# Third result table for the last scattered expert, a packed last chunk for the on-chip combine, and a re-split of the final loads, adds and stores over the queues

A Trainium2 kernel in raw Bass, reviewed for correctness before it was run.

## The reference

~~~python
import numpy as np
import jax
import jax.numpy as jnp
def _softmax(x, axis=-1):
    return jax.nn.softmax(x, axis=axis)
def _gelu(x):
    return jax.nn.gelu(x, approximate=True)
def _silu(x):
    return jax.nn.silu(x)
def _sigmoid(x):
    return jax.nn.sigmoid(x)
def _layernorm(x, axis=-1, eps=1e-05):
    m = jnp.mean(x, axis=axis, keepdims=True)
    v = jnp.var(x, axis=axis, keepdims=True)
    return (x - m) / jnp.sqrt(v + eps)
def _scatter_add(tgt, idx, src, axis=0):
    return tgt.at[idx].add(src)
def _segment_sum(src, seg, n):
    return jax.ops.segment_sum(src, seg, n)
kernel_name = 'mk_flamingo_gated_d1_seqx_r8_79acd5'
def setup_inputs(seed: int=0):
    np.random.seed(seed)
    _w = jnp.asarray
    def _rec_inputs():
        import jax
        import jax.numpy as jnp
        _rk = jax.random.key(seed)
        x = -0.0002928 + 1 * jax.random.normal(jax.random.fold_in(_rk, 1), (2, 512, 128), jnp.float32)
        _lenS = 512 - jax.random.randint(jax.random.fold_in(_rk, 7), (2,), 0, max(1, 512 // 4) + 1, jnp.int32)
        _lenS2 = 154 - jax.random.randint(jax.random.fold_in(_rk, 8), (2,), 0, max(1, 154 // 4) + 1, jnp.int32)
        _ctx_1024P = jax.random.normal(jax.random.fold_in(_rk, 11), (2, 16, 128), jnp.float32)
        _ctx_1024c = jax.random.dirichlet(jax.random.fold_in(_rk, 511), 0.3 * jnp.ones((16,), jnp.float32), (2, 154))
        _ctx_1024t = jnp.einsum('bsk,bkd->bsd', _ctx_1024c, _ctx_1024P)
        _ctx_1024t = _ctx_1024t * jax.lax.rsqrt(jnp.mean(jnp.square(_ctx_1024t)) + 1e-12) * 0.953939
        ctx_1024 = -1.39393e-06 + 0.999914 * (_ctx_1024t + 0.3 * jax.random.normal(jax.random.fold_in(_rk, 611), (2, 154, 128), jnp.float32))
        _g = jax.random.normal(jax.random.fold_in(_rk, 9001), (2, 1), jnp.float32)
        _g = jnp.sign(_g) * jnp.maximum(jnp.abs(_g), 1.0) + (_g == 0) * 1.0
        g_xattn = _g[0]
        g_ffn = _g[1]
        return (x, ctx_1024, g_xattn, g_ffn)
    x, ctx_1024, g_xattn, g_ffn = _rec_inputs()
    def _L0_xattn_setup():
        import jax, jax.numpy as jnp
        import numpy as np
        EMBED_DIM = 128
        NUM_HEADS = 16
        HEAD_DIM = EMBED_DIM // NUM_HEADS
        key = jax.random.key(seed)
        ks = jax.random.split(key, 7)
        B, S, E = (2, 256, EMBED_DIM)
        scale = 1.0 / np.sqrt(E)
        return {'query': jax.random.normal(ks[0], (B, S, E), dtype=jnp.float32), 'key': jax.random.normal(ks[1], (B, S, E), dtype=jnp.float32), 'value': jax.random.normal(ks[2], (B, S, E), dtype=jnp.float32), 'Wq': jax.random.normal(ks[3], (E, E), dtype=jnp.float32) * scale, 'Wk': jax.random.normal(ks[4], (E, E), dtype=jnp.float32) * scale, 'Wv': jax.random.normal(ks[5], (E, E), dtype=jnp.float32) * scale, 'Wo': jax.random.normal(ks[6], (E, E), dtype=jnp.float32) * scale}
    _L0_xattn_all = _L0_xattn_setup()
    _L0_xattn_in = {k: v for k, v in _L0_xattn_all.items() if k in ('Wq', 'Wk', 'Wv', 'Wo')}
    del _L0_xattn_all
    def _L0_ffn_setup():
        import jax, jax.numpy as jnp
        import numpy as np
        DIM = 128
        N_EXPERTS = 8
        TOPK = 2
        CAPACITY_FACTOR = 1.25
        B, S = (2, 256)
        def _moe(x, Wr, W1, b1, W2, b2):
            Bsz, Sl, D = x.shape
            E = Wr.shape[1]
            T = Bsz * Sl
            capacity = max(1, int(T * CAPACITY_FACTOR / E))
            xt = x.reshape(T, D)
            probs_full = jax.nn.softmax(xt @ Wr, axis=-1)
            topv, topi = jax.lax.top_k(probs_full, TOPK)
            topv = topv / jnp.sum(topv, axis=-1, keepdims=True)
            onehot = jax.nn.one_hot(topi, E, dtype=x.dtype)
            rank = jnp.cumsum(onehot, axis=0)
            keep = (rank <= capacity).astype(x.dtype) * onehot
            w = jnp.einsum('tk,tke->te', topv, keep)
            h = jax.nn.gelu(jnp.einsum('td,edf->etf', xt, W1) + b1[:, None, :], approximate=False)
            y = jnp.einsum('etf,efd->etd', h, W2) + b2[:, None, :]
            out = jnp.einsum('te,etd->td', w, y)
            return out.reshape(Bsz, Sl, D)
        key = jax.random.key(seed)
        ks = jax.random.split(key, 6)
        D, E, F = (DIM, N_EXPERTS, 4 * DIM)
        x = jax.random.normal(ks[0], (B, S, D), dtype=jnp.float32)
        Wr = jax.random.normal(ks[1], (D, E), dtype=jnp.float32) * (1.0 / np.sqrt(D))
        W1 = jax.random.normal(ks[2], (E, D, F), dtype=jnp.float32) * (1.0 / np.sqrt(D))
        b1 = jnp.zeros((E, F), dtype=jnp.float32)
        W2 = jax.random.normal(ks[3], (E, F, D), dtype=jnp.float32) * (1.0 / np.sqrt(F))
        b2 = jnp.zeros((E, D), dtype=jnp.float32)
        return {'x': x, 'Wr': Wr, 'W1': W1, 'b1': b1, 'W2': W2, 'b2': b2}
    _L0_ffn_all = _L0_ffn_setup()
    _L0_ffn_in = {k: v for k, v in _L0_ffn_all.items() if k in ('Wr', 'W1', 'b1', 'W2', 'b2')}
    del _L0_ffn_all
    return {'x': x, 'ctx_1024': ctx_1024, 'g_xattn': g_xattn, 'g_ffn': g_ffn, 'L0_xattn_Wq': _L0_xattn_in['Wq'], 'L0_xattn_Wk': _L0_xattn_in['Wk'], 'L0_xattn_Wv': _L0_xattn_in['Wv'], 'L0_xattn_Wo': _L0_xattn_in['Wo'], 'L0_ffn_Wr': _L0_ffn_in['Wr'], 'L0_ffn_W1': _L0_ffn_in['W1'], 'L0_ffn_b1': _L0_ffn_in['b1'], 'L0_ffn_W2': _L0_ffn_in['W2'], 'L0_ffn_b2': _L0_ffn_in['b2']}
def reference(x, ctx_1024, g_xattn, g_ffn, L0_xattn_Wq, L0_xattn_Wk, L0_xattn_Wv, L0_xattn_Wo, L0_ffn_Wr, L0_ffn_W1, L0_ffn_b1, L0_ffn_W2, L0_ffn_b2):
    import jax
    import jax.numpy as jnp
    def _L0_xattn_ref(query, key, value, Wq, Wk, Wv, Wo):
        import jax, jax.numpy as jnp
        import numpy as np
        EMBED_DIM = 128
        NUM_HEADS = 16
        HEAD_DIM = EMBED_DIM // NUM_HEADS
        B, Sq, E = query.shape
        Sk = key.shape[1]
        H, D = (NUM_HEADS, HEAD_DIM)
        def split_heads(x, S):
            return x.reshape(B, S, H, D).transpose(0, 2, 1, 3)
        Q = split_heads(query @ Wq.T, Sq)
        K = split_heads(key @ Wk.T, Sk)
        V = split_heads(value @ Wv.T, Sk)
        scores = jnp.einsum('bhqd,bhkd->bhqk', Q, K) / jnp.sqrt(jnp.float32(D))
        causal = jnp.tril(jnp.ones((Sq, Sk), dtype=bool))
        scores = jnp.where(causal[None, None, :, :], scores, -jnp.inf)
        attn = jax.nn.softmax(scores, axis=-1)
        attn = jnp.nan_to_num(attn, nan=0.0)
        out = jnp.einsum('bhqk,bhkd->bhqd', attn, V)
        out = out.transpose(0, 2, 1, 3).reshape(B, Sq, E)
        return out @ Wo.T
    def _L0_ffn_ref(x, Wr, W1, b1, W2, b2):
        import jax, jax.numpy as jnp
        import numpy as np
        DIM = 128
        N_EXPERTS = 8
        TOPK = 2
        CAPACITY_FACTOR = 1.25
        B, S = (2, 256)
        def _moe(x, Wr, W1, b1, W2, b2):
            Bsz, Sl, D = x.shape
            E = Wr.shape[1]
            T = Bsz * Sl
            capacity = max(1, int(T * CAPACITY_FACTOR / E))
            xt = x.reshape(T, D)
            probs_full = jax.nn.softmax(xt @ Wr, axis=-1)
            topv, topi = jax.lax.top_k(probs_full, TOPK)
            topv = topv / jnp.sum(topv, axis=-1, keepdims=True)
            onehot = jax.nn.one_hot(topi, E, dtype=x.dtype)
            rank = jnp.cumsum(onehot, axis=0)
            keep = (rank <= capacity).astype(x.dtype) * onehot
            w = jnp.einsum('tk,tke->te', topv, keep)
            h = jax.nn.gelu(jnp.einsum('td,edf->etf', xt, W1) + b1[:, None, :], approximate=False)
            y = jnp.einsum('etf,efd->etd', h, W2) + b2[:, None, :]
            out = jnp.einsum('te,etd->td', w, y)
            return out.reshape(Bsz, Sl, D)
        return _moe(x, Wr, W1, b1, W2, b2)
    x = x + jnp.tanh(g_xattn[0]) * _L0_xattn_ref(_layernorm(x, axis=-1), ctx_1024, ctx_1024, L0_xattn_Wq, L0_xattn_Wk, L0_xattn_Wv, L0_xattn_Wo)
    x = x + jnp.tanh(g_ffn[0]) * _L0_ffn_ref(_layernorm(x, axis=-1), L0_ffn_Wr, L0_ffn_W1, L0_ffn_b1, L0_ffn_W2, L0_ffn_b2)
    return x
_drawn_inputs = setup_inputs
def setup_inputs(seed=0):
    import zlib
    import numpy as np
    out = dict(_drawn_inputs(seed))
    spreads = {'L0_ffn_b1': (0.0, 0.1), 'L0_ffn_b2': (0.0, 0.1)}
    factors = {}
    for name, (base, spread) in spreads.items():
        noise = np.random.default_rng([zlib.crc32(name.encode()), seed]).standard_normal(out[name].shape)
        drawn = base * np.exp(spread * noise) if base else spread * noise
        out[name] = jnp.asarray(drawn.astype(out[name].dtype))
    for name, factor in factors.items():
        out[name] = (out[name] * factor).astype(out[name].dtype)
    return out
~~~

## The kernel before

This version passed the check below.

Parts that the change does not touch are left out, as marked.

~~~python
from contextlib import ExitStack
import concourse.bass as bass
from concourse import mybir
F32 = mybir.dt.float32
F32R = mybir.dt.float32r
BF16 = mybir.dt.bfloat16
F16 = mybir.dt.float16
U32 = mybir.dt.uint32
ALU = mybir.AluOpType
ACT = mybir.ActivationFunctionType
AX = mybir.AxisListType
P = 128
B, S, D = 2, 512, 128
C = 154
H, HD = 16, 8
T = B * S
NT = T // P
QT = S // P
C1 = C - P
CP = P + 32
Q1 = S - P
E, F = 8, 512
FC = F // P
TOPK = 2
CAP = max(1, int(T * 1.25 / E))
SLOTS = TOPK * CAP
ST = -(-SLOTS // P)
STORED = E - 2
PLACES = (E * SLOTS // P + 1) * P
LAST = SLOTS - (ST - 1) * P
ROW = 132
SCALE = float(HD) ** -0.5
NEG = -1e30
EPS = 1e-5
FAR = 8192.0
NG = 4 * B
VW = 32
ONES_AT = (2 * HD, HD + 1)
SPLIT_FIRST = 4
ON_CHIP = 2
PRODUCTS = ((0, 0), (0, 1), (1, 0))
def groups_of_heads(qt):
    if qt == 0:
        return [(4 * n, 4, P) for n in range(4)]
    return [(0, 3, C), (3, 3, C), (6, 3, C), (9, 3, C), (12, 2, C), (14, 2, C)]
def build(nc, x, ctxT, gx, gf, wqT, wkT, wvT, woT, wr, w1, b1T, w2, b2T, out):
    with ExitStack() as stack:
        def sb(name, shape, dt=F32):
            return stack.enter_context(nc.sbuf_tensor(name, shape, dt))
        def psum(name, shape, dt=F32):
            return stack.enter_context(nc.psum_tensor(name, shape, dt))
        def sem(name):
            return stack.enter_context(nc.semaphore(name))
        slots = nc.dram_tensor("slots", (PLACES, ROW), F32, kind="Internal").ap()
        results = nc.dram_tensor("results", (TOPK * T, D), F32, kind="Internal").ap()
        X = sb("X", [P, NT, D])
        CT = sb("CT", [P, B, P + 4 * 32])
        WQ, WK, WV = (sb(n, [P, D]) for n in ("WQ", "WK", "WV"))
        wo_out = sb("wo_out", [P, D + E])
        WO = wo_out[:, 0:D]
        WOR = wo_out[:, D:D + E]
        WR = sb("WR", [P, E])
        W1 = sb("W1", [P, 2, F])
        B1 = sb("B1", [P, E, FC])
        W2 = sb("W2", [P, 2, FC, D])
        B2 = sb("B2", [P, E])
        G = sb("G", [P, 2])
# ... lines 68 to 127 left out
        WOT = wo_wr[:, 0:D]
        WRC = wo_wr[:, D:D + E]
# ... lines 130 to 153 left out
        def sel(e, t):
            return sel_first[:, e, t, :] if t < QT else sel_last[:, e, t - QT, :]
        xsT = q_all[:, 0:2 * 2 * SLOTS].rearrange("p (t w s) -> p t w s", t=2, w=2)
        hT = late[:, 0:2 * FC * SLOTS].rearrange("p (t c s) -> p t c s", t=2, c=FC)
        hT_part = shared[:, 0:2 * 2 * FC * SLOTS].rearrange("p (t w c s) -> p t w c s", t=2, w=2, c=FC)
        w1_part = w1_all[:, :].rearrange("p (e w f) -> p e w f", e=E, w=2)
        w2_low = sb("w2_low", [P, SPLIT_FIRST, 2, FC, D], F32R)
        w2_high = q_pack_all[:, 0:(E - SPLIT_FIRST) * 2 * FC * D].rearrange(
            "p (e w c d) -> p e w c d", e=E - SPLIT_FIRST, w=2, c=FC)
        choice_rows = xn_all[:, :].rearrange("p (k n d) -> p k n d", k=TOPK, n=NT)
        token_row = W1[:, :, :].rearrange("p n f -> p (n f)")
        y_last = W2[:, :, :, :].rearrange("p n c d -> p (n c d)")[:, 0:2 * ST * D].rearrange(
            "p (e n d) -> p e n d", e=2, n=ST)
        sumT = late[:, 0:2 * QT * P].rearrange("p (h q) -> p h q", h=2)
        fin = X
        def pick(e, n):
            return w1_all[:, 2 * F * n:2 * F * n + T] if e == STORED else w2_low[:, n].rearrange("p w c d -> p (w c d)")
        y_part = [pick(e, ST)[:, 0:2 * ST * D].rearrange("p (w n d) -> p w n d", w=2, n=ST)
                  for e in range(STORED, E)]
        def gathered(e):
            return ((sc1, av)[e] if e < ON_CHIP else turn[e % 2])[:, 0:SLOTS]
        def w1_whole(e):
            return W1[:, e % 2] if e < SPLIT_FIRST else w_late[:, e - SPLIT_FIRST, 0]
        def w2_whole(e):
            return W2[:, e % 2] if e < SPLIT_FIRST else w_late[:, e - SPLIT_FIRST, 1].rearrange(
# ... lines 179 to 221 left out
        xs_in = [sem(f"xs_in{e}") for e in range(E)]
        xsT_high = sem("xsT_high")
        xsT_ps, xsT_ready = sem("xsT_ps"), sem("xsT_ready")
        h_ps, h_ready, h_split, h_high = sem("h_ps"), sem("h_ready"), sem("h_split"), sem("h_high")
        yT_ps, yT_ready, y_ps, y_ready = sem("yT_ps"), sem("yT_ready"), sem("y_ps"), sem("y_ready")
        back = [sem(f"back{n}") for n in range(2)]
        token_ready, pick_ready, y_split = sem("token_ready"), sem("pick_ready"), sem("y_split")
        sum_ps, sum_copied, sum_turned = sem("sum_ps"), sem("sum_copied"), sem("sum_turned")
        padded, weights_ready, index_ready = sem("padded"), sem("weights_ready"), sem("index_ready")
        choice_in = [[sem(f"choice_in{k}{h}") for h in range(2)] for k in range(TOPK)]
        fin_ready, stored = sem("fin_ready"), sem("stored")
        x_d = x.rearrange("(n p) d -> p n d", p=P)
        out_d = out.rearrange("(n p) d -> p n d", p=P)
        res_d = results.rearrange("(g p n) d -> p g n d", g=TOPK, p=P)
        NPIECES = 4
        blocks = ((0, QT), (QT, NT))
        HALVES = ((QT, QT + 2), (QT + 2, NT))
        ROUTER = {2: "weights", 3: 0}
        EARLY = 5
        maxima_todo = [(b, qt, *h) for b in range(B) for i in range(4) for qt in range(QT)
                       for h in groups_of_heads(qt) if h[0] // 4 == i]
        shares = (7, 8, 6, 6, 6, 5, 5, 1)
        maxima_first = maxima_todo[:shares[0]]
        FIRST_HEADS = 6
# ... lines 246 to 252 left out
        def _(sp):
            sp.dma_start(X[:, 0:QT, :], x_d[:, 0:QT, :]).then_inc(x_in[0], 16)
            sp.dma_start(CT[:, :, 0:C], ctxT[:, :, 0:C]).then_inc(ctx_in, 16)
            sp.dma_start(CT[:, :, C:CP], ctxT[:, :, 0:CP - C]).then_inc(ctx_in, 16)
            sp.dma_start(X[:, QT:NT, :], x_d[:, QT:NT, :]).then_inc(x_in[1], 16)
            sp.dma_start(WV[:, :], wvT).then_inc(wv_in, 16)
            sp.wait_ge(zero_ready, 1)
            sp.dma_start(slots.rearrange("(p n) r -> p n r", p=P),
                         slot0[:, :].unsqueeze(1).to_broadcast([P, PLACES // P, ROW])).then_inc(laid, 16)
            def clear_table(g):
                sp.dma_start(res_d[:, g], zeros[:, :].unsqueeze(1).to_broadcast([P, NT, D])).then_inc(laid, 16)
            for g in range(TOPK):
                clear_table(g)
            sp.dma_start(G[:, 0:1], gx.partition_broadcast(P)).then_inc(small_in, 16)
            sp.dma_start(G[:, 1:2], gf.partition_broadcast(P)).then_inc(small_in, 16)
            sp.dma_start(WR[:, :], wr).then_inc(small_in, 16)
            sp.dma_start(B1[:, :, :], b1T).then_inc(small_in, 16)
            sp.dma_start(WO[:, :], woT).then_inc(wo_in, 16)
            sp.dma_start(B2[:, :], b2T).then_inc(wo_in, 16)
            for e in range(E):
                if 2 <= e < SPLIT_FIRST:
                    sp.wait_ge(w_split, e - 1)
                if e == SPLIT_FIRST:
                    sp.wait_ge(pv_done, NG - 1)
                if e == SPLIT_FIRST + 2:
                    sp.wait_ge(pv_done, NG)
                sp.dma_start(w1_whole(e), w1[e]).then_inc(w_in[e], 16)
                sp.dma_start(w2_whole(e), w2[e].rearrange("(c p) d -> p c d", p=P)).then_inc(w_in[e], 16)
            sp.wait_ge(sent, 16 * NT * TOPK)
            sp.wait_ge(xsT_ps, ON_CHIP)
            for e in (ON_CHIP, *range(ON_CHIP), *range(ON_CHIP + 1, E)):
                r = slice(0, ROW) if e >= ON_CHIP else slice(D, ROW)
                sp.dma_start(xs[:, e, :, r], slots[e * SLOTS:e * SLOTS + ST * P, r].rearrange(
                    "(n p) r -> p n r", p=P)).then_inc(xs_in[e], 16)
            for n in range(2):
                sp.wait_ge(back[n], 16 * ST * STORED // 2)
            for k in range(TOPK):
                sp.dma_start(choice_rows[:, k, 0:QT], res_d[:, k, 0:QT]).then_inc(choice_in[k][0], 16)
            n = NT // NPIECES
            for c in range(NPIECES):
                sp.wait_ge(fin_ready, c + 1)
                sp.dma_start(out_d[:, n * c:n * c + n, :], fin[:, n * c:n * c + n, :]).then_inc(stored, 16)
            sp.wait_ge(stored, 16 * NPIECES)
        @block.gpsimd
        def _(pool):
            steps = [0]
            def step(ins):
                steps[0] += 1
                ins.then_inc(pool_step, 1)
# ... lines 302 to 325 left out
            def root(tiles, n):
                pool.wait_ge(var_ready, n)
                nc.gpsimd.tensor_tensor(rstd[:, slice(*tiles)], mean_var[:, slice(*tiles), 1],
                                        half[:, slice(*tiles)], ALU.pow).then_inc(rstd_ready, 1)
            step(pool.memset(mask_q[:, :, :], 0.0))
            pool.affine_select(out=mask_q[:, :, :], in_=mask_q[:, :, :], compare_op=ALU.is_ge, fill=NEG,
# ... lines 332 to 382 left out
            pool.iota(place_no[:, :, :], pattern=[[SLOTS, ON_CHIP], [1, SLOTS]], base=0, channel_multiplier=0,
                      allow_small_or_imprecise_dtypes=True)
            pool.memset(rows[:, :, D:ROW], 0.0)
            pool.memset(chosen_first[:, 0:1], 1.0)
            step(pool.memset(chosen_first[:, 1:ST], 0.0))
            step(pool.memset(chosen_first[0:CAP - P, 1:2], 1.0))
            pool.memset(table_row[:, :, 0:1], 0.0)
            step(pool.memset(table_row[:, :, 1:ST], float(T)))
            step(pool.memset(table_row[0:CAP - P, :, 1:2], 0.0))
            pool.iota(rows[:, :, D], pattern=[[1, NT]], base=0, channel_multiplier=NT,
                      allow_small_or_imprecise_dtypes=True).then_inc(consts3, 1)
            def split_weights(n):
                e = n // 2
                pool.wait_ge(w_in[e], 32)
                w, part = ((w1_whole(e), w1_part[:, e]), (w2_whole(e), w2_part(e)))[n % 2]
                step(pool.tensor_copy(part[:, 0], w))
                last = pool.tensor_tensor(part[:, 1], w, part[:, 0], ALU.subtract)
                if n % 2:
                    last.then_inc(w_split, 1)
# ... lines 402 to 406 left out
            def send(k, t, choices=range(TOPK)):
                pool.wait_ge(slot_ready, k + 1)
                pool.wait_ge(ediff_ready, k + 1)
                pool.wait_ge(rows_ready, 1 if k == 0 else 2 + t - QT)
                for c in (TOPK * t + n for n in choices):
                    nc.gpsimd.indirect_dma_start(
                        out=slots, out_offset=bass.IndirectOffsetOnAxis(ap=slot_of[:, c:c + 1], axis=0),
                        in_=rows[:, t, :], in_offset=None,
                        bounds_check=E * SLOTS - 1, oob_is_err=False).then_inc(sent, 16)
            for g in range(NG):
                if g == NG - 1:
                    root(blocks[0], 3)
                later_keys(g)
                if g < SPLIT_FIRST:
                    split_weights(2 * g)
                    split_weights(2 * g + 1)
                if g == SPLIT_FIRST:
                    pool.wait_ge(pool_step, steps[0])
                    pool.iota(token_row, pattern=[[1, NT], [NT, P]], base=0, channel_multiplier=0,
                              allow_small_or_imprecise_dtypes=True).then_inc(token_ready, 1)
            pool.wait_ge(laid, 16 * (1 + TOPK))
            pool.wait_ge(consts3, 2)
            for t in range(QT - 1):
                send(0, t)
            send(0, QT - 1, range(TOPK - 1))
            root(blocks[1], 4)
            send(0, QT - 1, range(TOPK - 1, TOPK))
            for t in range(QT, NT):
                send(1, t)
            for e in range(STORED):
                pool.wait_ge(index_ready, 1 if e <= ON_CHIP else 2)
                pool.wait_ge(y_ready, e + 1)
                for n in range(ST):
                    m = P if n < ST - 1 else LAST
                    nc.gpsimd.indirect_dma_start(
                        out=results, out_offset=bass.IndirectOffsetOnAxis(ap=result_of[0:m, e, n:n + 1], axis=0),
                        in_=y[0:m, e % 2, n, :], in_offset=None,
                        bounds_check=TOPK * T - 1, oob_is_err=False).then_inc(back[e % 2], 16)
        @block.tensor
        def _(pe):
            uses, full = [0], [0]
            occupied = [None, None]
            def bank(reader=None):
                n = uses[0] % 2
                uses[0] += 1
                if occupied[n]:
                    pe.wait_ge(*occupied[n])
                if reader is None:
                    full[0] += 1
                    reader = (turn_free, full[0])
# ... lines 457 to 542 left out
            def last_scores(g):
# ... lines 544 to 548 left out
                pe.matmul(sc1[:, 0:32], identb[:, :], mask_k1[:, :], start=False, stop=True,
                          skip_group_check=True).then_inc(sc_full, 1)
            def values(g):
                b, i = divmod(g, 4)
# ... lines 553 to 561 left out
            def last_values(g):
                b, i = divmod(g, 4)
                at = 4 * VW * i - HD * (i % 2)
                pe.matmul(av[:, P:S], v1[:, b].rearrange("p i j d -> p (i j d)")[:, at:at + 4 * VW], p1[:, g % 2, :],
                          start=False, stop=True, skip_group_check=True).then_inc(pv_done, 1)
            def fold_parts(pair):
                pe.wait_ge(oT_ready, pair + 1)
# ... lines 569 to 630 left out
            def given_logits(b, ps):
# ... lines 632 to 634 left out
                return mm
            def router(part):
                ps = bank()
                if part == "weights":
# ... lines 639 to 743 left out
            def gather_on_chip(e, k):
# ... lines 745 to 749 left out
                for part, ready in enumerate((rows_high, rows_split)):
                    for t in range(*blocks[k]):
                        pe.wait_ge(ready, 1 if k == 0 else 2 + (t - QT) // 2)
                        mm = pe.matmul(ps, rows_part[:, part, t, :], sel(e, t), start=(t == part == 0),
                                       stop=(t == NT - 1 and part == 1), skip_group_check=True)
# ... lines 755 to 769 left out
            def gather(e):
# ... lines 771 to 779 left out
                mm.then_inc(xsT_ps, 1)
            def up(e, finished=None, then_gather=None):
                if e < SPLIT_FIRST:
                    pe.wait_ge(w_split, e + 1)
# ... lines 784 to 788 left out
                for c in range(FC):
# ... lines 790 to 797 left out
                    if finished is not None and c == FC - 2:
                        turn_results(finished)
            def down(e, chunks=range(FC)):
                ps = (sc1, av)[e % 2][:, 0:SLOTS]
                if e >= 2:
                    pe.wait_ge(y_ready, e - 1)
                for c in chunks:
                    if c % 2 == 0:
# ... lines 806 to 826 left out
            down(1)
            gather(ON_CHIP)
            turn_results(1)
            for e in range(ON_CHIP, E):
                if ON_CHIP < e < E - 1:
                    gather(e + 1)
                up(e, e - 2 if e >= ON_CHIP + 2 else None, ON_CHIP + 1 if e == ON_CHIP else None)
                if e > ON_CHIP:
                    down(e - 1)
            def pick_results(e, h):
                pe.wait_ge(y_split, e - STORED + 1)
                for n in range(ST):
                    pe.wait_ge(pick_ready, ST * (e - STORED) + n + 1)
                    for part in range(2):
                        mm = pe.matmul(turn[h][:, :], y_part[e - STORED][:, part, n, :],
                                       pick(e, n)[:, h * QT * P:(h + 1) * QT * P],
                                       start=(e == STORED and n == part == 0),
                                       stop=(e == E - 1 and n == ST - 1 and part == 1), skip_group_check=True)
                if e == E - 1:
                    mm.then_inc(sum_ps, 1)
            def turn_sums(h):
                pe.wait_ge(h_ready, FC * E)
                pe.wait_ge(sum_copied, h + 1)
                for n in range(QT):
                    mm = pe.transpose(sc[:, h, n * P:n * P + P], sumT[:, h, n * P:n * P + P], identf[:, :])
                mm.then_inc(sum_turned, 1)
            turn_results(E - 2)
            down(E - 1)
            pick_results(E - 2, 0)
            turn_results(E - 1)
            pick_results(E - 2, 1)
            for h in range(2):
                pick_results(E - 1, h)
            for h in range(2):
                turn_sums(h)
        @block.scalar
        def _(act):
            act.dma_start(WK[:, :], wkT).then_inc(wk_in, 16)
            act.dma_start(WQ[:, :], wqT).then_inc(wq_in, 16)
            def clear(dst, n):
                return act.activation(dst, zeros[:, :].unsqueeze(1).to_broadcast([P, n, D]), ACT.Copy)
            act.wait_ge(zero_ready, 1)
            clear(v_all[:, :], 2 * B * H * VW // D).then_inc(zeroed, 1)
            clear(top[:, :, :, :].rearrange("p t h d -> p (t h d)"), QT * H * 4 * HD // D).then_inc(zeroed, 1)
            act.wait_ge(kv_ps, 1)
            act.activation(kT[:, :, :], sc1[:, 0:B * CP], ACT.Copy).then_inc(kT_ready, 1)
            def turned_rows(b):
                act.wait_ge(xnT_ps, b + 1)
                act.activation(xnT[:, b, :], sc[:, b, :], ACT.Copy).then_inc(xnT_ready, 1)
            def high_queries(b):
                act.wait_ge(q_ps, b + 1)
                act.activation(qT[:, 0, b, :], (sc[:, 2, :], sc1[:, :])[b], ACT.Copy).then_inc(q_high, 1)
            turned_rows(0)
            high_queries(0)
# ... lines 881 to 885 left out
            def place_values():
                act.wait_ge(kv_ps, 2)
                act.wait_ge(zeroed, 1)
                act.activation(v0[:, :, :, 0:HD],
                               av[:, 0:B * D].rearrange("p (b h d) -> p b h d", b=B, h=H),
                               ACT.Copy).then_inc(v_ready, 1)
                for j in range(4):
                    q = slice(32 * j, 32 * j + C1)
                    last_keys = av[q, B * D:2 * B * D].rearrange("p (b j i d) -> p b j i d", b=B, j=4, i=4)
                    act.activation(v1[q, :, :, j, 0:HD], last_keys[:, :, j], ACT.Copy).then_inc(v_ready, 1)
            turned_rows(1)
            place_values()
            high_queries(1)
            def pack(g):
                act.wait_ge(q_packed_ps, g + 1)
                act.activation(q_pack[:, g % 4, g // 4, :], pack_home[g][:, :], ACT.Copy).then_inc(q_packed, 1)
            act.wait_ge(k_packed, 4)
            pack(0)
            act.wait_ge(small_in, 64)
            act.activation(gate[:, :], G[:, :], ACT.Tanh).then_inc(gate_ready, 1)
            def high_weights(e):
                act.wait_ge(w_in[e], 32)
                act.activation(w1_part[:, e, 0], w1_whole(e), ACT.Copy)
                act.activation(w2_part(e)[:, 0], w2_whole(e), ACT.Copy).then_inc(w_high, 1)
            def copy_values(pair):
                act.wait_ge(pv_done, 2 * pair + 2)
                if pair >= 2:
                    act.wait_ge(turn_full, use_of["fold", pair - 2])
                act.activation(oT[:, pair % 2, :], av[:, :], ACT.Copy).then_inc(oT_ready, 1)
            def exp_of_difference(k):
                tiles = slice(*blocks[k])
# ... lines 917 to 943 left out
            def high_of_rows(t0, t1):
                tiles = slice(t0, t1)
                act.wait_ge(rows_ready, 1 + max(0, t1 - QT))
                act.activation(rows_part[:, 0, tiles, :], rows[:, tiles, 0:D], ACT.Copy).then_inc(rows_high, 1)
            high_of_rows(*blocks[0])
            copy_values(NG // 2 - 1)
# ... lines 950 to 955 left out
            def high_rows(e):
                act.wait_ge(xsT_ps, e + 1)
                if e >= 2:
                    act.wait_ge(h_ps, FC * (e - 1))
                act.activation(xsT[:, e % 2, 0, :], gathered(e), ACT.Copy).then_inc(xsT_high, 1)
            def add_bias(e):
                act.wait_ge(yT_ps, e + 1)
# ... lines 963 to 968 left out
            def hidden(e):
                if e >= 2:
                    act.wait_ge(h_split, 2 * e - 2)
                for c in range(FC):
                    act.wait_ge(h_ps, FC * e + c + 1)
                    act.activation(hT[:, e % 2, c, :], sc[:, c, 0:SLOTS], ACT.Gelu,
                                   bias=B1[:, e, c:c + 1]).then_inc(h_ready, 1)
                    if e >= ON_CHIP and c == 1:
                        act.wait_ge(h_ready, FC * e + 2)
                        act.wait_ge(yT_ps, e - 1)
                        act.activation(hT_part[:, e % 2, 0, 0:2, 0:SLOTS], hT[:, e % 2, 0:2, :],
                                       ACT.Copy).then_inc(h_high, 1)
            for e in range(ON_CHIP):
                high_rows(e)
                hidden(e)
            for e in range(ON_CHIP):
                add_bias(e)
            high_rows(ON_CHIP)
            for e in range(ON_CHIP, E):
                if e + 1 < E:
                    high_rows(e + 1)
                hidden(e)
                if e > ON_CHIP:
                    add_bias(e - 1)
            add_bias(E - 1)
            for n in range(2):
                act.wait_ge(back[n], 16 * ST * STORED // 2)
            for k in range(TOPK):
                act.dma_start(choice_rows[:, k, QT:NT], res_d[:, k, QT:NT]).then_inc(choice_in[k][1], 16)
            for h in range(2):
                act.wait_ge(sum_ps, h + 1)
                act.activation(sumT[:, h, :], turn[h][:, :], ACT.Copy).then_inc(sum_copied, 1)
        @block.vector
        def _(dve):
            steps, uses, norms = [0], [0], [0]
            def step(ins):
                steps[0] += 1
                ins.then_inc(vec_step, 1)
                dve.wait_ge(vec_step, steps[0])
            def bank():
                uses[0] += 1
                dve.wait_ge(turn_full, uses[0])
                return homes[uses[0] - 1]
            def statistics(tiles, src):
# ... lines 1013 to 1018 left out
                v = mean_var[:, slice(*tiles), 1]
                dve.tensor_scalar(v, v, EPS, None, ALU.add).then_inc(var_ready, 1)
            def layernorm(tiles, src, dst, ready):
                norms[0] += 1
# ... lines 1023 to 1041 left out
            def copy_turned(dst, k):
                t0, t1 = blocks[k]
                ps = bank()
                dve.tensor_copy(dst[:, t0 % QT * P:t0 % QT * P + (t1 - t0) * P],
                                ps[:, 0:(t1 - t0) * P]).then_inc(turn_free, 1)
            def router(part):
                ps = bank()
                if part == "weights":
                    dve.tensor_copy(wo_wr[:, :], ps[:, 0:D + E]).then_inc(turn_free, 1)
                    dve.wait_ge(turn_free, uses[0])
                else:
                    dve.tensor_copy(WOR, ps[:, QT * E:QT * E + E])
                    given_part(part, ps).then_inc(turn_free, 1)
                    dve.wait_ge(turn_free, uses[0])
                dve.sem_inc(router_ready, 1)
# ... lines 1057 to 1060 left out
            def first_projected():
                dve.wait_ge(gate_ready, 1)
                for t in range(0, QT, 2):
# ... lines 1064 to 1067 left out
                    dve.scalar_tensor_tensor(x1[:, tiles, :], ps[:, :, 0:D], gate[:, 0:1], X[:, tiles, :],
                                             ALU.mult, ALU.add).then_inc(turn_free, 1)
                dve.wait_ge(turn_free, uses[0])
                statistics(blocks[0], x1)
# ... lines 1072 to 1076 left out
            def add_attention(k):
                tiles = slice(*blocks[k])
                ps = bank()
                dve.scalar_tensor_tensor(x1[:, tiles, :].rearrange("p t d -> p (t d)"),
                                         ps[:, 0:(tiles.stop - tiles.start) * D], gate[:, 0:1],
                                         X[:, tiles, :].rearrange("p t d -> p (t d)"),
                                         ALU.mult, ALU.add).then_inc(turn_free, 1)
            def row_logits(k):
                t0, t1 = blocks[k]
                ps = bank()
                dve.wait_ge(gate_ready, 1)
                dve.scalar_tensor_tensor(logits[:, t0:t1, :], ps[:, 0:(t1 - t0) * E].rearrange("p (t e) -> p t e", e=E),
                                         gate[:, 0:1], given[:, t0:t1, :], ALU.mult, ALU.add).then_inc(turn_free, 1)
                dve.wait_ge(turn_free, uses[0])
            def largest(k):
# ... lines 1092 to 1142 left out
            def low_of_rows(n, t0, t1):
                tiles = slice(t0, t1)
                dve.wait_ge(rows_high, n + 1)
                dve.tensor_tensor(rows_part[:, 1, tiles, :], rows[:, tiles, 0:D], rows_part[:, 0, tiles, :],
                                  ALU.subtract).then_inc(rows_split, 1)
            def scale_difference(k):
                tiles = slice(*blocks[k])
                dve.tensor_tensor(diff[:, tiles], diff[:, tiles], rstd[:, tiles], ALU.mult).then_inc(diff_ready, 1)
            def place(k):
# ... lines 1152 to 1163 left out
                dve.tensor_tensor(slot_of[:, cols], first[:, cols], over[:, cols],
                                  ALU.add).then_inc(slot_ready, 1)
            dve.memset(pack_k_raw, 0.0)
            dve.memset(pack_q_raw, 0.0).then_inc(cleared, 1)
# ... lines 1168 to 1172 left out
            dve.wait_ge(consts2, 1)
            dve.tensor_reduce(minus_one[:, :], minus_raw[:, :, :], AX.XY, ALU.add).then_inc(minus_ready, 1)
            dve.wait_ge(kT_ready, 1)
            step(dve.tensor_copy(kT_part[:, 0], kT[:, :, :]))
            dve.tensor_tensor(kT_part[:, 1], kT[:, :, :], kT_part[:, 0], ALU.subtract).then_inc(kT_split, 1)
            dve.tensor_tensor(kTr[:, 0, 0:FIRST_HEADS],
                              kT_part[:, 0, 0, 0:C].unsqueeze(1).to_broadcast([P, FIRST_HEADS, C]),
# ... lines 1180 to 1182 left out
            def low_queries(b):
                dve.wait_ge(q_high, b + 1)
                dve.tensor_tensor(qT[:, 1, b, :], (sc[:, 2, :], sc1[:, :])[b], qT[:, 0, b, :],
                                  ALU.subtract).then_inc(q_ready, 1)
            low_queries(0)
            dve.wait_ge(zeroed, 2)
            maxima(maxima_first)
            low_queries(1)
            for g in range(EARLY):
# ... lines 1192 to 1197 left out
                if g == 1:
                    dve.wait_ge(rstd_ready, 2)
                    dve.tensor_tensor(std[:, :], mean_var[:, :, 1], rstd[:, :], ALU.mult)
                    dve.tensor_scalar(centre[:, :], identf[:, :], -1.0 / D, None, ALU.add).then_inc(centre_ready, 1)
                    dve.wait_ge(centre_ready, 1)
                if g in ROUTER:
# ... lines 1204 to 1226 left out
            dve.wait_ge(rstd_ready, 4)
            last_tiles = slice(*blocks[1])
            dve.scalar_tensor_tensor(shift[:, last_tiles], mean_var[:, last_tiles, 0], -1.0, rstd[:, last_tiles],
                                     ALU.mult, ALU.mult).then_inc(shift_ready, 1)
            scale_difference(1)
            place(1)
            select_rows(1, 0)
            for n, pair in enumerate(HALVES):
                low_of_rows(1 + n, *pair)
            def results_and_weights(batch):
                for e in range(batch.start, batch.stop):
                    dve.wait_ge(xs_in[e], 16)
                second = xs[:, batch, :, D + 1]
                in_row = [P, batch.stop - batch.start, ST]
                dve.tensor_tensor(result_of[:, batch, :], xs[:, batch, :, D], table_row[:, batch, :],
                                  ALU.add).then_inc(index_ready, 1)
                dve.tensor_scalar(share[:, 0, batch, :], second, 1.0, None, ALU.add)
                step(dve.tensor_tensor(share[:, 1, batch, :], second,
                                       chosen_first[:, :].unsqueeze(1).to_broadcast(in_row), ALU.max))
                step(dve.reciprocal(share[:, 2, batch, :], share[:, 0, batch, :]))
                dve.scalar_tensor_tensor(slot_weight[:, batch, :], share[:, 1, batch, :], gate[:, 1:2],
                                         share[:, 2, batch, :], ALU.mult, ALU.mult).then_inc(weights_ready, 1)
            def low_rows(e):
                dve.wait_ge(xsT_high, e + 1)
                dve.tensor_tensor(xsT[:, e % 2, 1, :], gathered(e), xsT[:, e % 2, 0, :],
                                  ALU.subtract).then_inc(xsT_ready, 1)
            def results_out(e):
                dve.wait_ge(y_ps, e + 1)
                dve.wait_ge(weights_ready, 1 if e <= ON_CHIP else 2)
                if 2 <= e < STORED:
                    dve.wait_ge(back[e % 2], 16 * ST * (e // 2))
                dve.tensor_tensor(y[:, e % 2, :, :] if e < STORED else y_last[:, e - STORED], (sc1, av)[e % 2][:, 0:ST * D]
                                  .rearrange("p (n d) -> p n d", d=D),
                                  slot_weight[:, e, :].unsqueeze(2).to_broadcast([P, ST, D]),
                                  ALU.mult).then_inc(y_ready, 1)
            def split_hidden(e, chunks=range(0, FC, 2)):
                t = e % 2
                if e >= 2:
                    dve.wait_ge(yT_ps, e - 1)
                for c in chunks:
                    dve.wait_ge(h_ready, FC * e + c + 2)
                    h = hT[:, t, c:c + 2, :]
                    if e >= ON_CHIP and c == 0:
                        dve.wait_ge(h_high, e - ON_CHIP + 1)
                    else:
                        step(dve.tensor_copy(hT_part[:, t, 0, c:c + 2, 0:SLOTS], h))
                    dve.tensor_tensor(hT_part[:, t, 1, c:c + 2, 0:SLOTS], h, hT_part[:, t, 0, c:c + 2, 0:SLOTS],
                                      ALU.subtract).then_inc(h_split, 1)
            dve.memset(yT[:, :, SLOTS:ST * P], 0.0).then_inc(padded, 1)
            def low_weights(e):
                dve.wait_ge(w_high, e - SPLIT_FIRST + 1)
                dve.tensor_tensor(w1_part[:, e, 1], w1_whole(e), w1_part[:, e, 0], ALU.subtract)
                dve.tensor_tensor(w2_part(e)[:, 1], w2_whole(e), w2_part(e)[:, 0],
                                  ALU.subtract).then_inc(w_late_split, 1)
            def mark_tokens(e, n):
                dve.wait_ge(token_ready, 1)
                dve.tensor_scalar(pick(e, n)[:, :], token_row[:, :], xs[:, e, n, D:D + 1], None,
                                  ALU.is_equal).then_inc(pick_ready, 1)
            def split_results(e):
                i = e - STORED
                dve.wait_ge(y_ready, e + 1)
                step(dve.tensor_copy(y_part[i][:, 0], y_last[:, i]))
                dve.tensor_tensor(y_part[i][:, 1], y_last[:, i], y_part[i][:, 0], ALU.subtract).then_inc(y_split, 1)
            low_rows(0)
            select_rows(1, 1)
            split_hidden(0, (0,))
            low_rows(1)
            split_hidden(0, (2,))
            split_hidden(1)
            low_weights(SPLIT_FIRST)
            low_rows(2)
            results_and_weights(slice(0, 3))
            results_out(0)
            low_rows(3)
            results_out(1)
            split_hidden(2)
            low_weights(SPLIT_FIRST + 1)
# ... lines 1304 to 1313 left out
            split_hidden(5)
            results_out(4)
            low_rows(7)
            mark_tokens(6, 0)
            mark_tokens(6, 1)
            split_hidden(6)
            results_out(5)
            mark_tokens(6, 2)
            split_hidden(7)
            results_out(6)
            split_results(6)
            mark_tokens(7, 0)
            mark_tokens(7, 1)
            mark_tokens(7, 2)
            results_out(7)
            split_results(7)
            for h in range(2):
                tiles = slice(QT * h, QT * h + QT)
                for k in range(TOPK):
                    dve.wait_ge(choice_in[k][h], 16)
                    step(dve.tensor_tensor(fin[:, tiles, :], fin[:, tiles, :], choice_rows[:, k, tiles], ALU.add))
            n = NT // NPIECES
            for c in range(NPIECES):
                tiles = slice(n * c, n * c + n)
                h, at = divmod(n * c, QT)
                dve.wait_ge(sum_turned, h + 1)
                dve.tensor_tensor(fin[:, tiles, :], fin[:, tiles, :], sc[:, h, at * P:(at + n) * P].rearrange(
                    "p (n d) -> p n d", n=n), ALU.add).then_inc(fin_ready, 1)
def kernel(x, ctx_1024, g_xattn, g_ffn, L0_xattn_Wq, L0_xattn_Wk, L0_xattn_Wv, L0_xattn_Wo,
           L0_ffn_Wr, L0_ffn_W1, L0_ffn_b1, L0_ffn_W2, L0_ffn_b2):
    import numpy as np
    from concourse import bacc
    from concourse.bass_utils import run_bass_kernel_spmd
    woT = np.transpose(np.reshape(L0_xattn_Wo, (D, 4, 2, 2, HD)), (2, 1, 3, 4, 0)).reshape(D, D)
    arrays = {
# ... lines 1349 to 1364 left out
    for name, a in arrays.items():
        arrays[name] = a = np.ascontiguousarray(a)
        args.append(nc.dram_tensor(name, a.shape, mybir.dt.from_np(a.dtype), kind="ExternalInput").ap())
    out = nc.dram_tensor("out", (T, D), F32, kind="ExternalOutput").ap()
# ... lines 1369 to 1372 left out
~~~

## The change

The change shortens the tail of the mixture-of-experts combine. Expert 5, the last one scattered to DRAM, gets its own table, so the two choice tables can be loaded and added as soon as experts 0 to 4 have landed. For the experts combined on the tensor engine, the 64-slot last chunk holds its high part in partitions 0–63 and its low part in 64–127, so one matmul replaces two. The high-part copies move to the scalar engine, and the final stores alternate between the two hardware DMA queues.

~~~diff
--- before.py
+++ after.py
@@ -37,8 +37,9 @@
 VW = 32
 ONES_AT = (2 * HD, HD + 1)
 SPLIT_FIRST = 4
 ON_CHIP = 2
+TABLES = TOPK + 1
 PRODUCTS = ((0, 0), (0, 1), (1, 0))
 def groups_of_heads(qt):
     if qt == 0:
         return [(4 * n, 4, P) for n in range(4)]
@@ -51,9 +52,9 @@
             return stack.enter_context(nc.psum_tensor(name, shape, dt))
         def sem(name):
             return stack.enter_context(nc.semaphore(name))
         slots = nc.dram_tensor("slots", (PLACES, ROW), F32, kind="Internal").ap()
-        results = nc.dram_tensor("results", (TOPK * T, D), F32, kind="Internal").ap()
+        results = nc.dram_tensor("results", (TABLES * T, D), F32, kind="Internal").ap()
         X = sb("X", [P, NT, D])
         CT = sb("CT", [P, B, P + 4 * 32])
         WQ, WK, WV = (sb(n, [P, D]) for n in ("WQ", "WK", "WV"))
         wo_out = sb("wo_out", [P, D + E])
@@ -160,8 +161,10 @@
         w2_low = sb("w2_low", [P, SPLIT_FIRST, 2, FC, D], F32R)
         w2_high = q_pack_all[:, 0:(E - SPLIT_FIRST) * 2 * FC * D].rearrange(
             "p (e w c d) -> p e w c d", e=E - SPLIT_FIRST, w=2, c=FC)
         choice_rows = xn_all[:, :].rearrange("p (k n d) -> p k n d", k=TOPK, n=NT)
+        late_rows = sb("late_rows", [P, NT, D])
+        last_token = sb("last_token", [P, E - STORED])
         token_row = W1[:, :, :].rearrange("p n f -> p (n f)")
         y_last = W2[:, :, :, :].rearrange("p n c d -> p (n c d)")[:, 0:2 * ST * D].rearrange(
             "p (e n d) -> p e n d", e=2, n=ST)
         sumT = late[:, 0:2 * QT * P].rearrange("p (h q) -> p h q", h=2)
@@ -227,13 +230,16 @@
         back = [sem(f"back{n}") for n in range(2)]
         token_ready, pick_ready, y_split = sem("token_ready"), sem("pick_ready"), sem("y_split")
         sum_ps, sum_copied, sum_turned = sem("sum_ps"), sem("sum_copied"), sem("sum_turned")
         padded, weights_ready, index_ready = sem("padded"), sem("weights_ready"), sem("index_ready")
-        choice_in = [[sem(f"choice_in{k}{h}") for h in range(2)] for k in range(TOPK)]
+        choice_in = [sem(f"choice_in{k}") for k in range(TOPK)]
+        late_in = [sem(f"late_in{h}") for h in range(2)]
+        last_tokens = sem("last_tokens")
+        y_high = sem("y_high")
         fin_ready, stored = sem("fin_ready"), sem("stored")
         x_d = x.rearrange("(n p) d -> p n d", p=P)
         out_d = out.rearrange("(n p) d -> p n d", p=P)
-        res_d = results.rearrange("(g p n) d -> p g n d", g=TOPK, p=P)
+        res_d = results.rearrange("(g p n) d -> p g n d", g=TABLES, p=P)
         NPIECES = 4
         blocks = ((0, QT), (QT, NT))
         HALVES = ((QT, QT + 2), (QT + 2, NT))
         ROUTER = {2: "weights", 3: 0}
@@ -260,9 +266,9 @@
             sp.dma_start(slots.rearrange("(p n) r -> p n r", p=P),
                          slot0[:, :].unsqueeze(1).to_broadcast([P, PLACES // P, ROW])).then_inc(laid, 16)
             def clear_table(g):
                 sp.dma_start(res_d[:, g], zeros[:, :].unsqueeze(1).to_broadcast([P, NT, D])).then_inc(laid, 16)
-            for g in range(TOPK):
+            for g in range(TABLES):
                 clear_table(g)
             sp.dma_start(G[:, 0:1], gx.partition_broadcast(P)).then_inc(small_in, 16)
             sp.dma_start(G[:, 1:2], gf.partition_broadcast(P)).then_inc(small_in, 16)
             sp.dma_start(WR[:, :], wr).then_inc(small_in, 16)
@@ -283,14 +289,16 @@
             for e in (ON_CHIP, *range(ON_CHIP), *range(ON_CHIP + 1, E)):
                 r = slice(0, ROW) if e >= ON_CHIP else slice(D, ROW)
                 sp.dma_start(xs[:, e, :, r], slots[e * SLOTS:e * SLOTS + ST * P, r].rearrange(
                     "(n p) r -> p n r", p=P)).then_inc(xs_in[e], 16)
-            for n in range(2):
-                sp.wait_ge(back[n], 16 * ST * STORED // 2)
+            sp.wait_ge(back[0], 16 * ST * STORED // 2)
+            sp.wait_ge(back[1], 16 * ST * (STORED // 2 - 1))
             for k in range(TOPK):
-                sp.dma_start(choice_rows[:, k, 0:QT], res_d[:, k, 0:QT]).then_inc(choice_in[k][0], 16)
+                sp.dma_start(choice_rows[:, k], res_d[:, k]).then_inc(choice_in[k], 16)
+            sp.wait_ge(back[1], 16 * ST * STORED // 2)
+            sp.dma_start(late_rows[:, 0:QT], res_d[:, TOPK, 0:QT]).then_inc(late_in[0], 16)
             n = NT // NPIECES
-            for c in range(NPIECES):
+            for c in range(0, NPIECES, 2):
                 sp.wait_ge(fin_ready, c + 1)
                 sp.dma_start(out_d[:, n * c:n * c + n, :], fin[:, n * c:n * c + n, :]).then_inc(stored, 16)
             sp.wait_ge(stored, 16 * NPIECES)
         @block.gpsimd
@@ -388,8 +396,9 @@
             step(pool.memset(chosen_first[0:CAP - P, 1:2], 1.0))
             pool.memset(table_row[:, :, 0:1], 0.0)
             step(pool.memset(table_row[:, :, 1:ST], float(T)))
             step(pool.memset(table_row[0:CAP - P, :, 1:2], 0.0))
+            step(pool.memset(table_row[:, STORED - 1, :], float(TOPK * T)))
             pool.iota(rows[:, :, D], pattern=[[1, NT]], base=0, channel_multiplier=NT,
                       allow_small_or_imprecise_dtypes=True).then_inc(consts3, 1)
             def split_weights(n):
                 e = n // 2
@@ -423,9 +432,9 @@
                 if g == SPLIT_FIRST:
                     pool.wait_ge(pool_step, steps[0])
                     pool.iota(token_row, pattern=[[1, NT], [NT, P]], base=0, channel_multiplier=0,
                               allow_small_or_imprecise_dtypes=True).then_inc(token_ready, 1)
-            pool.wait_ge(laid, 16 * (1 + TOPK))
+            pool.wait_ge(laid, 16 * (1 + TABLES))
             pool.wait_ge(consts3, 2)
             for t in range(QT - 1):
                 send(0, t)
             send(0, QT - 1, range(TOPK - 1))
@@ -440,9 +449,9 @@
                     m = P if n < ST - 1 else LAST
                     nc.gpsimd.indirect_dma_start(
                         out=results, out_offset=bass.IndirectOffsetOnAxis(ap=result_of[0:m, e, n:n + 1], axis=0),
                         in_=y[0:m, e % 2, n, :], in_offset=None,
-                        bounds_check=TOPK * T - 1, oob_is_err=False).then_inc(back[e % 2], 16)
+                        bounds_check=TABLES * T - 1, oob_is_err=False).then_inc(back[e % 2], 16)
         @block.tensor
         def _(pe):
             uses, full = [0], [0]
             occupied = [None, None]
@@ -832,17 +841,17 @@
                     gather(e + 1)
                 up(e, e - 2 if e >= ON_CHIP + 2 else None, ON_CHIP + 1 if e == ON_CHIP else None)
                 if e > ON_CHIP:
                     down(e - 1)
-            def pick_results(e, h):
+            def pick_results(e, h, chunks=range(ST)):
                 pe.wait_ge(y_split, e - STORED + 1)
-                for n in range(ST):
+                for n in chunks:
                     pe.wait_ge(pick_ready, ST * (e - STORED) + n + 1)
-                    for part in range(2):
+                    for part in range(2 if n < ST - 1 else 1):
                         mm = pe.matmul(turn[h][:, :], y_part[e - STORED][:, part, n, :],
                                        pick(e, n)[:, h * QT * P:(h + 1) * QT * P],
                                        start=(e == STORED and n == part == 0),
-                                       stop=(e == E - 1 and n == ST - 1 and part == 1), skip_group_check=True)
+                                       stop=(e == E - 1 and n == ST - 1), skip_group_check=True)
                 if e == E - 1:
                     mm.then_inc(sum_ps, 1)
             def turn_sums(h):
                 pe.wait_ge(h_ready, FC * E)
@@ -851,10 +860,11 @@
                     mm = pe.transpose(sc[:, h, n * P:n * P + P], sumT[:, h, n * P:n * P + P], identf[:, :])
                 mm.then_inc(sum_turned, 1)
             turn_results(E - 2)
             down(E - 1)
-            pick_results(E - 2, 0)
+            pick_results(E - 2, 0, range(1))
             turn_results(E - 1)
+            pick_results(E - 2, 0, range(1, ST))
             pick_results(E - 2, 1)
             for h in range(2):
                 pick_results(E - 1, h)
             for h in range(2):
@@ -977,8 +987,11 @@
                         act.wait_ge(h_ready, FC * e + 2)
                         act.wait_ge(yT_ps, e - 1)
                         act.activation(hT_part[:, e % 2, 0, 0:2, 0:SLOTS], hT[:, e % 2, 0:2, :],
                                        ACT.Copy).then_inc(h_high, 1)
+            def high_results(e):
+                act.wait_ge(y_ready, e + 1)
+                act.activation(y_part[e - STORED][:, 0], y_last[:, e - STORED], ACT.Copy).then_inc(y_high, 1)
             for e in range(ON_CHIP):
                 high_rows(e)
                 hidden(e)
             for e in range(ON_CHIP):
@@ -989,16 +1002,20 @@
                     high_rows(e + 1)
                 hidden(e)
                 if e > ON_CHIP:
                     add_bias(e - 1)
+            high_results(E - 2)
             add_bias(E - 1)
-            for n in range(2):
-                act.wait_ge(back[n], 16 * ST * STORED // 2)
-            for k in range(TOPK):
-                act.dma_start(choice_rows[:, k, QT:NT], res_d[:, k, QT:NT]).then_inc(choice_in[k][1], 16)
+            high_results(E - 1)
+            act.wait_ge(back[1], 16 * ST * STORED // 2)
+            act.dma_start(late_rows[:, QT:NT], res_d[:, TOPK, QT:NT]).then_inc(late_in[1], 16)
             for h in range(2):
                 act.wait_ge(sum_ps, h + 1)
                 act.activation(sumT[:, h, :], turn[h][:, :], ACT.Copy).then_inc(sum_copied, 1)
+            n = NT // NPIECES
+            for c in range(1, NPIECES, 2):
+                act.wait_ge(fin_ready, c + 1)
+                act.dma_start(out_d[:, n * c:n * c + n, :], fin[:, n * c:n * c + n, :]).then_inc(stored, 16)
         @block.vector
         def _(dve):
             steps, uses, norms = [0], [0], [0]
             def step(ins):
@@ -1235,8 +1252,11 @@
                 low_of_rows(1 + n, *pair)
             def results_and_weights(batch):
                 for e in range(batch.start, batch.stop):
                     dve.wait_ge(xs_in[e], 16)
+                if batch.stop == E:
+                    for r in (slice(0, LAST), slice(LAST, P)):
+                        dve.tensor_copy(last_token[r, :], xs[0:LAST, STORED:E, ST - 1, D]).then_inc(last_tokens, 1)
                 second = xs[:, batch, :, D + 1]
                 in_row = [P, batch.stop - batch.start, ST]
                 dve.tensor_tensor(result_of[:, batch, :], xs[:, batch, :, D], table_row[:, batch, :],
                                   ALU.add).then_inc(index_ready, 1)
@@ -1279,15 +1299,21 @@
                 dve.tensor_tensor(w2_part(e)[:, 1], w2_whole(e), w2_part(e)[:, 0],
                                   ALU.subtract).then_inc(w_late_split, 1)
             def mark_tokens(e, n):
                 dve.wait_ge(token_ready, 1)
-                dve.tensor_scalar(pick(e, n)[:, :], token_row[:, :], xs[:, e, n, D:D + 1], None,
+                dve.wait_ge(last_tokens, P // LAST)
+                i = e - STORED
+                dve.tensor_scalar(pick(e, n)[:, :], token_row[:, :],
+                                  xs[:, e, n, D:D + 1] if n < ST - 1 else last_token[:, i:i + 1], None,
                                   ALU.is_equal).then_inc(pick_ready, 1)
             def split_results(e):
                 i = e - STORED
-                dve.wait_ge(y_ready, e + 1)
-                step(dve.tensor_copy(y_part[i][:, 0], y_last[:, i]))
-                dve.tensor_tensor(y_part[i][:, 1], y_last[:, i], y_part[i][:, 0], ALU.subtract).then_inc(y_split, 1)
+                dve.wait_ge(y_high, i + 1)
+                n = ST - 1
+                dve.tensor_tensor(y_part[i][LAST:P, 0, n], y_last[0:LAST, i, n], y_part[i][0:LAST, 0, n],
+                                  ALU.subtract)
+                dve.tensor_tensor(y_part[i][:, 1, 0:n], y_last[:, i, 0:n], y_part[i][:, 0, 0:n],
+                                  ALU.subtract).then_inc(y_split, 1)
             low_rows(0)
             select_rows(1, 1)
             split_hidden(0, (0,))
             low_rows(1)
@@ -1322,22 +1348,24 @@
             split_hidden(7)
             results_out(6)
             split_results(6)
             mark_tokens(7, 0)
+            results_out(7)
+            split_results(7)
             mark_tokens(7, 1)
             mark_tokens(7, 2)
-            results_out(7)
-            split_results(7)
-            for h in range(2):
-                tiles = slice(QT * h, QT * h + QT)
-                for k in range(TOPK):
-                    dve.wait_ge(choice_in[k][h], 16)
-                    step(dve.tensor_tensor(fin[:, tiles, :], fin[:, tiles, :], choice_rows[:, k, tiles], ALU.add))
+            for k in range(TOPK):
+                dve.wait_ge(choice_in[k], 16)
+                step(dve.tensor_tensor(fin[:, :, :], fin[:, :, :], choice_rows[:, k], ALU.add))
             n = NT // NPIECES
             for c in range(NPIECES):
                 tiles = slice(n * c, n * c + n)
                 h, at = divmod(n * c, QT)
-                dve.wait_ge(sum_turned, h + 1)
+                if at == 0:
+                    dve.wait_ge(late_in[h], 16)
+                    halves = slice(QT * h, QT * h + QT)
+                    step(dve.tensor_tensor(fin[:, halves, :], fin[:, halves, :], late_rows[:, halves, :], ALU.add))
+                    dve.wait_ge(sum_turned, h + 1)
                 dve.tensor_tensor(fin[:, tiles, :], fin[:, tiles, :], sc[:, h, at * P:(at + n) * P].rearrange(
                     "p (n d) -> p n d", n=n), ALU.add).then_inc(fin_ready, 1)
 def kernel(x, ctx_1024, g_xattn, g_ffn, L0_xattn_Wq, L0_xattn_Wk, L0_xattn_Wv, L0_xattn_Wo,
            L0_ffn_Wr, L0_ffn_W1, L0_ffn_b1, L0_ffn_W2, L0_ffn_b2):
~~~

## The check

The check is the build for the chip, then a run in the instruction-level simulator with its race detector on. The run must end, and the outputs must be finite and agree with the reference within bounds. The ways it can end:

A. it passes
B. a data race: two accesses to the same memory (SBUF, PSUM or DRAM) that nothing orders, a PSUM bank conflict among them
C. a semaphore race: a wait that different increments can meet, or an increment or clear that is not ordered with a wait and can change what the wait sees
D. deadlock or hang: instructions wait on each other for ever, whether the build finds the cycle, the simulator stops, or the run times out
E. NaN or inf turns up in an output or on the way
F. wrong values: finite, but they differ from the reference by more than the check allows
G. a read of memory that was never written or still holds another tile's data, or an access out of bounds
H. the build refuses the kernel: no space, an operand or instruction that the hardware rules do not allow, or a check of the builder such as low-precision accumulation
I. the chip stops the program with an error

## The review, before the run

Constants: `CAP`=160, `SLOTS`=320, `ST`=3, `LAST`=64, `STORED`=6, `TABLES`=3.

**DRAM `results` (least trusted).** SP loads `res_d[:, 0]` and `res_d[:, 1]` after `back[0]` ≥ 144 and `back[1]` ≥ 96, while expert 5's scatters may still be in flight.
- Expert 5 lands only in rows 2048–3071, because `table_row[:, STORED - 1, :]` is 2048. The bytes are disjoint.
- The scatter names `out=results` in full. A detector that charged an indirect DMA with the whole tensor would report a race. The earlier version already left three scatters per expert mutually unordered on this tensor and passed. That favours exact rows, unless same-queue DMAs count as ordered.

**Partial wait on `back[1]`.** Experts 1 and 3 contribute 2·3·16 = 96. Expert 5 cannot add early: `results_out(5)` waits for `back[1]` ≥ 16·3·2 = 96 before raising `y_ready` to 6, and Pool waits for that. So 96 means exactly experts 1 and 3. The late loads wait for the full 144.

**Scatter indices.** A token selects expert 5 at most once, so rows in table 2 are unique. If empty slots carry `FAR` = 8192, they become 10240, above the bound 3071, and are skipped. `laid` is 16·(1+3) = 64, matching one slot fill and three clears.

**`table_row`.** The new memset overlaps the unstepped column-0 memset. Stepped Pool memsets stand between them, and `consts3` is raised later. `rows` already uses this pattern.

**`last_token`.** The two copies follow the `xs_in` waits of the batch ending at `E`. `weights_ready` ≥ 2 for the later experts implies that this batch runs before `results_out(3)`, so also before `mark_tokens(6, 0)`. Two increments meet `P // LAST` = 2.

**`y_part`.**
- ACT writes `[:, 0]` after `y_ready` ≥ e+1. That wait chains through `y_ps` to PE, past the last use of expert 3's weights in those bytes.
- DVE waits for `y_high`, then writes low values over `[64:128, 0, 2]` and `[:, 1, 0:2]`. `y_split` sits on the second instruction of the in-order engine.
- Both SBUF inputs of the shifted subtraction start at partition 0, so the Trainium skill's "VectorE: DVE Perf Modes" hazard of two inputs in different quadrants does not arise. Output at partition 64 is quadrant aligned.
- `[:, 1, 2]` is never written, but `range(2 if n < ST - 1 else 1)` never reads it.

**Combine matmul.** For n = 2, rows 0–63 pair high values with the token marks, and rows 64–127 pair low values with the same marks. The sum is the former two products. `start` fires once per bank, and `stop` and `sum_ps` fall on the last matmul. `turn_results(7)` runs between chunks of the open `turn[0]` group but writes another bank.

**Deadlock.**
- `high_results(6)` needs `results_out(6)`, which needs `add_bias(6)`, already issued on ACT.
- PE's first pick needs `y_split` ≥ 1 and `pick_ready` ≥ 1, both ahead of `results_out(7)` on DVE.
- `add_bias(7)` follows `high_results(6)` and needs only `down(7)`, issued before the pick.
- `results_out(7)` → `high_results(7)` → `split_results(7)` → marks 5 and 6 has no cycle. `pick_ready` reaches 6, as PE expects.

**Tail.** `choice_in[k]`, `late_in[h]` and `sum_turned` guard each addition, and `step` orders the overlapping updates of `fin`. SP takes `fin_ready` 1 and 3, ACT takes 2 and 4. Four stores make `stored` 64, which SP awaits. `late_rows` is filled by two disjoint DMAs before each half is read.

**`choice_rows` over `xn_all`.** It is now overwritten one expert earlier. The visible code between `results_out(4)` and `results_out(5)` uses other buffers. The omitted aliases are a small risk.

**Space.** `late_rows` adds 4 KiB per partition to a kernel that overlays heavily. The total cannot be computed from the visible lines. Semaphores grow by two.

**Numerics.** The high/low products are the same and the additions are only reordered.

A 72%, B 13%, C 2%, D 2%, E 1%, F 3%, G 2%, H 4%, I 1%.

Forecast: A

## The result

The version passed the check. It also gave the right result on a Trainium2 chip.

## Why

The version passed the build and the simulator with its race detector on, and gave the right result on a Trainium2 chip. No run with a part left out is shown, so the reasons below come from the code. Every broken variant named here is not run.

**Early load of tables 0 and 1.** SP waits for `back[0]` ≥ 16·3·6/2 = 144 and `back[1]` ≥ 16·3·2 = 96.
- The 96 can only come from experts 1 and 3. `results_out(5)` itself waits for `back[1]` ≥ 16·3·(5 // 2) = 96 before it raises `y_ready` to 6. Pool waits for `y_ready` ≥ 6 before it issues expert 5's scatters.
- Those scatters may overlap the loads, but `pool.memset(table_row[:, STORED - 1, :], float(TOPK * T))` sends them to rows 2048–3071.
- Without that memset, expert 5 would write the tables being loaded.
- With the old bound `TOPK * T - 1` and `oob_is_err=False`, expert 5's rows would have been dropped silently.

**Clearing the third table.** The loop over `TABLES` and the wait `16 * (1 + TABLES)` = 64 changed together. Had the wait stayed at 48, it would not by itself have ordered a scatter behind all three clears.

**The packed last chunk.**
- ACT copies all of `y_last` for one expert into part 0 and raises `y_high`. DVE waits for it, then writes the low parts of slots 0–63 over partitions 64–127 of chunk 2.
- `y_split` rides on the second subtraction, behind the first on one in-order engine.
- `last_token` holds the tokens of rows 0–63 in both halves, so each low part meets the mark of its own slot. With plain `xs[:, e, 2, D]`, rows 64–127 would carry the next expert's first 64 slots (for expert 7 the spare places after the last expert), because the load takes 384 rows while `SLOTS` is 320.
- What rows 64–127 held before can be overwritten. They belong to no slot of this expert, and `dve.memset(yT[:, :, SLOTS:ST * P], 0.0)` pads those columns of `yT` with zero.
- `[:, 1, 2]` is no longer written. `range(2 if n < ST - 1 else 1)` keeps PE from reading the old weight bytes there, and `stop` lost its `part == 1` term to match.

**Order at the end, without a cycle.**
- In ACT's code `high_results(6)` stands before `add_bias(7)`. It needs `results_out(6)`, which precedes `split_results(6)` on DVE.
- On PE, `down(7)` stands before the first pick, and `turn_results(7)` after it. That pick needs `y_split` ≥ 1 and `pick_ready` ≥ 1, both issued on DVE ahead of `results_out(7)`.
- Had the first pick asked for `y_split` ≥ 2, PE would have waited for `split_results(7)`, which stands behind `results_out(7)`, which needs the `turn_results(7)` that PE had not reached.
- `turn_results(7)` runs inside the open group of `turn[0]`. `results_out(7)` reads `av`, so its target is another tensor and the group's sums stay.

**Tail.** `fin` is updated under `step` up to the last addition, which raises `fin_ready` instead, and each piece is stored only after its own `fin_ready` count. The second `late_rows` addition touches tiles 4–7 only, while the first two stores read tiles 0–3. Two stores on SP and two on ACT make 64.

**Not settled.** Why the detector accepts scatters into `results` beside loads from it is not shown; the pass shows only that it does. The aliases of `xn_all` and the total SBUF use lie partly in lines left out. No timing is shown, so whether the tail became shorter is open.

## On a chip

On the chip the increments of several DMAs on one semaphore can mix; the Trainium skill's page "DMA: Bandwidth & Descriptors" says that a wait met by a later DMA's early increments can pass before the earlier data has landed. Here the code keeps expert 5's DMAs from being issued until `back[1]` has reached 96, and the chip run gave the right result. One chip run does not show every timing.

## The review in hindsight

The forecast was right. The deciding step was the one on the partial wait: "So 96 means exactly experts 1 and 3." It was closed by the wait inside `results_out(5)` and Pool's wait on `y_ready`, not by expected speed. The step on disjoint rows in table 2 closed the other half, and the 13% kept for B fitted the one point that code could not settle.

One step was right but argued too briefly. The review says of chunk 2 "The sum is the former two products" without saying what the former products held in rows 64–127. Those rows are no slot of this expert (for expert 6 they carry expert 7's tokens), so dropping them is right in any case. That the sum also stays the former one rests on `yT[:, :, SLOTS:ST * P]` being zeroed. The `padded` memset is printed and supports this, though the body of `turn_results` is left out. The omission did not touch the forecast.

## What to carry to other kernels

When a wait on a shared DMA semaphore is lowered to a partial count, show which DMAs can have added to it by then: check that the count is the full sum of the earlier ones, that the later ones cannot be issued before it is reached, and that the later ones touch other bytes than the work the wait releases or are ordered behind that work. When a table is added, follow its size through the clear loop, the count awaited, the index offset and the bounds check, since with `oob_is_err=False` a dropped out-of-range row raises no error. When spare rows of a matmul operand are put to use, check both operands row by row, and check that what the rows held before was zero or unused.
